# A change to a kernel

A Trainium2 kernel in raw Bass. Each change is traced through the code before it is run; then its result is given, and at the end why.

## The inputs

The reference program's inputs, by name, type and shape:

~~~text
x: float32 [4, 512, 256]
ctx_1024: float32 [4, 512, 256]
g_xattn: float32 [1]
g_ffn: float32 [1]
L0_xattn_Wq: float32 [256, 256]
L0_xattn_bq: float32 [256]
L0_xattn_Wk: float32 [256, 256]
L0_xattn_bk: float32 [256]
L0_xattn_Wv: float32 [256, 256]
L0_xattn_bv: float32 [256]
L0_xattn_Wo: float32 [256, 256]
L0_xattn_bo: float32 [256]
L0_ffn_w_router: float32 [256, 8]
L0_ffn_fc1_w: float32 [8, 256, 512]
L0_ffn_fc2_w: float32 [8, 256, 256]
L0_ffn_gate_w: float32 [256, 512]
L0_ffn_up_w: float32 [256, 512]
L0_ffn_down_w: float32 [512, 256]
~~~

## The kernel

This version passes the check below. Parts that the changes do not touch are left out, as marked.

~~~python
from contextlib import ExitStack
import concourse.bass as bass
from concourse import mybir
P = 128
ALU = mybir.AluOpType
ACT = mybir.ActivationFunctionType
AX = mybir.AxisListType
F32 = mybir.dt.float32
F32R = mybir.dt.float32r
U32 = mybir.dt.uint32
I32 = mybir.dt.int32
def flamingo_layer(nc, x, ctxT, g_xattn, g_ffn, WqT, bq, WkT, bk, WvT, bv, WoT, bo,
                   w_router, fc1_w, fc2_w, gate_w, up_w, down_w, out):
    B, S, D = x.shape
    H = 16
    DK = D // H
    T = B * S
    NT = T // P
    TB = S // P
    DC = D // P
# ... lines 21 to 25 left out
    G = 4
    NG = H // G
    GROUPS = B * NG
    TERMS = 3
    Q_PART = [0, 1, 0]
    K_PART = [0, 0, 1]
    UNIT = 2 * TERMS
    HALF = P // 2
    KS = TERMS * DK
    KM = KS + 2
    VW = 2 * DK
    VS = DK + 1
# ... lines 38 to 50 left out
    q_scr = nc.dram_tensor("q_parts", (B, 2, D, S), F32, kind="Internal").ap()
    k_scr = nc.dram_tensor("k_parts", (B, 2, D, S), F32, kind="Internal").ap()
    TURNED = GROUPS - 2
    r_scr = nc.dram_tensor("o_scales", (TURNED, G, S), F32, kind="Internal").ap()
# ... lines 55 to 60 left out
    with ExitStack() as stack:
        def sb(name, shape, dt=F32):
            return stack.enter_context(nc.sbuf_tensor(name, shape, dt))
        def sem(name):
            return stack.enter_context(nc.semaphore(name))
        def sems(name, n):
            return [sem(f"{name}{i}") for i in range(n)]
        ident = sb("ident", [P, P])
        before = sb("before", [P, P])
        ones = sb("ones", [P, P])
        W = {n: sb(f"w_{n}", [P, DC, D]) for n in "qkvo"}
# ... lines 72 to 92 left out
        minus_half = sb("minus_half", [P, NT])
        with nc.sbuf_tensor("QK", [P, 8192], F32R) as QK:
            pass
        R1 = sb("R1", [P, 8192])
        R2 = sb("R2", [P, 8192])
        R3 = sb("R3", [P, 8192])
        R4 = sb("R4", [P, NT * VROW + 1024])
        PS = stack.enter_context(nc.psum_tensor("PS", [P, 8, 512], F32))
        fc1 = R3[:, :].rearrange("p (c e n) -> p c e n", c=DC, e=E)
        XN = R2[:, 0:2048].rearrange("p (s t d) -> p s t d", s=2, t=TB)
        XNT = R2[:, 2048:4096].rearrange("p (s c n) -> p s c n", s=2, c=DC)
        CT = R2[:, 4096:6144].rearrange("p (s c n) -> p s c n", s=2, c=DC)
        QP = R3[:, 4096:8192].rearrange("p (j a n) -> p j a n", j=4, a=2)
        QS = [QK[:, 1024 * g:1024 * (g + 1)].rearrange("p (h n) -> p h n", h=2) for g in range(NG)]
        KST = [QK[:, 4096 + 1024 * g:4096 + 1024 * (g + 1)].rearrange("p (h n) -> p h n", h=2) for g in range(NG)]
        PT = R2[:, :].rearrange("p (k h n) -> p k h n", k=TB, h=G)
        VA = R4[:, 0:NT * VROW].rearrange("p (t w) -> p t w", t=NT)
        PART = [R3[:, 2560 + 512 * n:2560 + 512 * (n + 1)] for n in range(TB - 1)]
        OT = [R4[:, NT * VROW + 512 * i:NT * VROW + 512 * (i + 1)] for i in range(2)]
        nmax = sb("nmax", [P, 2, G * TB])
        nmax_parts = sb("nmax_parts", [P, 2, 2, G * TB])
        mturned = sb("mturned", [P, 2, 2 * G * TB])
        mparts = sb("mparts", [2 * G * TB, 2, P])
# ... lines 116 to 122 stand in the diff
        H2T = R1[:, 0:4096].rearrange("p (c n) -> p c n", c=DC)
        SG = R2[:, 4096:5120].rearrange("p (s n) -> p s n", s=2)
        HS = R1[:, 4096:8192].rearrange("p (s c n) -> p s c n", s=2, c=IC)
        XG = R4[:, 3072:3072 + UN * DT].rearrange("p (s d) -> p s d", s=UN)
        XGT = R4[:, 768:1536].rearrange("p (s d) -> p s d", s=UN)
        HE = R4[:, 1536:2304].rearrange("p (s d) -> p s d", s=UN)
        HET = R4[:, 2304:3072].rearrange("p (s d) -> p s d", s=UN)
        SE = R2[:, 5120:5888].rearrange("p (s d) -> p s d", s=UN)
        YE = R2[:, 5888:6656].rearrange("p (s d) -> p s d", s=UN)
        FU1 = R2[:, 0:4096].rearrange("p (g c n) -> p g c n", g=UP, c=DC)
        FU2 = R1[:, 4096:6144].rearrange("p (g c n) -> p g c n", g=UP, c=IE // P)
        GA = R3[:, :].rearrange("p (t k d) -> p t k d", t=NT, k=2)
        LG = sb("LG", [P, NT, E])
        mx8 = sb("mx8", [P, NT, 8])
        ix8 = sb("ix8", [P, NT, 8], U32)
        ixf = sb("ixf", [P, NT, 2])
        io8 = sb("io8", [P, E])
        io16 = sb("io16", [P, NT])
        io40 = sb("io40", [P, WHOLE])
        unit_at = sb("unit_at", [P, MIXED])
        unit_io = sb("unit_io", [1, 2, UP * MIXED])
        io4 = sb("io4", [P, UP])
        ecap = sb("ecap", [P, E])
# ... lines 146 to 175 left out
        w_in = {n: sem(f"w_in_{n}") for n in ("q", "k", "v", "o", "router", "shared", "fc1", "fc2", "bias", "small")}
        x_in = sems("x_in", B)
        ct_in = sems("ct_in", 2)
        const_ready, consts, units_io = sem("const_ready"), sem("consts"), sem("units_io")
        fu1_dve, fu1_act, fu2_dve, fu2_act = (sem(n) for n in ("fu1_dve", "fu1_act", "fu2_dve", "fu2_act"))
        scaled = sem("scaled")
        ln_stats, ln_mv, ln_ve, ln_rstd = sem("ln_stats"), sem("ln_mv"), sem("ln_ve"), sem("ln_rstd")
        xn_ready, xt_done, xnt_ready = sem("xn_ready"), sem("xt_done"), sem("xnt_ready")
        qk_done, v_done = sem("qk_done"), sem("v_done")
        wq_scaled = sem("wq_scaled")
        high_ready, low_ready, full_ready = sem("high_ready"), sem("low_ready"), sem("full_ready")
        qp_out = sems("qp_out", 4)
        va_ready = sem("va_ready")
        bv_ready, bvo_done, bo_scaled = sem("bv_ready"), sem("bvo_done"), sem("bo_scaled")
        va_ones = sem("va_ones")
        ld_group = sems("ld_group", NG)
        kones = sem("kones")
        smax_done, max_ready = sems("smax_done", 2), sem("max_ready")
        high_max, split_ready, turned_max, m_ready = sem("high_max"), sem("split_ready"), sem("turned_max"), sem("m_ready")
        m_in = sems("m_in", 2)
        summed = sem("summed")
        st_done, exp_done, pv_done, sums_out = sems("st_done", 2), sem("exp_done"), sem("pv_done"), sem("sums_out")
        ot_t, rden_ready, ctx_ready = sem("ot_t"), sem("rden_ready"), sem("ctx_ready")
        ctx_in = sems("ctx_in", 2)
        den_in, scale_out = sems("den_in", 2), sems("scale_out", 2)
        scale_ready, scale_in, ctx_scaled = sem("scale_ready"), sems("scale_in", 2), sem("ctx_scaled")
        ct_t, wo_done, x1_ready = (sem(n) for n in ("ct_t", "wo_done", "x1_ready"))
        ctt_ready, h2t_ready = sems("ctt_ready", DC), sems("h2t_ready", DC)
        wr_zero, lt_done, lt_ready = sem("wr_zero"), sem("lt_done"), sem("lt_ready")
        tg_bo_ready, x_biased = sem("tg_bo_ready"), sem("x_biased")
        h2_ready, h2_t, lg_done, lg_ready = (sem(n) for n in ("h2_ready", "h2_t", "lg_done", "lg_ready"))
        dve_route, chosen, ranked, placed = sem("dve_route"), sem("chosen"), sem("ranked"), sem("placed")
        counted, table_ready, gap_ready, exp_sc = sem("counted"), sem("table_ready"), sem("gap_ready"), sem("exp_sc")
        tokens_in, token_of, dest_ready, combined = (sem(n) for n in ("tokens_in", "token_of", "dest_ready", "combined"))
        zero_ready, zero_out, padded, scattered = sem("zero_ready"), sem("zero_out"), sem("padded"), sem("scattered")
        gu_done, silu_ready, hs_ready, down_done, base_ready = (sem(n) for n in ("gu_done", "silu_ready", "hs_ready", "down_done", "base_ready"))
        xg_in = sems("xg_in", UN)
        xg_t, xgt_ready, h1_done, se_ready, he_ready, he1 = (sem(n) for n in ("xg_t", "xgt_ready", "h1_done", "se_ready", "he_ready", "he1"))
        he_t, het_ready, y_done, y_ready = (sem(n) for n in ("he_t", "het_ready", "y_done", "y_ready"))
        y_out = sems("y_out", UN)
        ga_in = sems("ga_in", B)
        tile_ready, out_done = sem("tile_ready"), sem("out_done")
        block = stack.enter_context(nc.Block())
        def wait(eng, s, n):
            if not isinstance(n, int) or n > 0:
                eng.wait_ge(s, n)
        def mixed(j):
            return j in MIXED_AT
        def rows_in(j):
            return sum(16 * UP if mixed(i) else 16 for i in range(j % UN, j + 1, UN))
        def table_column(j):
# ... lines 227 to 229 left out
        STEPS = GROUPS * TB
# ... lines 231 to 250 left out
        def ring_bank(*name):
            return (TURN_OF[name] + 2) % 4
        def pairs_at(i, kt):
            first = EARLY + TB * (TB * i + kt)
            return [n for n in range(first, first + TB, 2) if n < GROUPS * G * TB]
        BE = B - 2
        COMBINED = ((0, 0, 0, 8), (2, 2, 2, 2))
        TAIL = TB * GROUPS - 6
# ... lines 259 to 287 left out
        def ctt(b, c):
            n = DC * b + c
            return CTX[:, n, :] if n < TURNED // 2 else CTT
        def times(i):
            return 16 * (i // 2 + 1)
        def pack_heads(queue, i, heads, done):
            for j in heads:
                at = G * DK * (i % 2) + DK * j
                queue.dma_start(CTX[at:at + DK, i // 2, :], OT[i % 2][P // G * j:P // G * j + DK, :]).then_inc(done[i % 2], 16)
        @block.sync
        def _(sp):
            sp.dma_start(CT[:, 0, :, :], ctxT[:, 0:S].rearrange("(c p) n -> p c n", p=P)).then_inc(ct_in[0], 16)
            sp.dma_start(W["k"][:, :, :], WkT.rearrange("(c p) n -> p c n", p=P)).then_inc(w_in["k"], 16)
            sp.dma_start(W["q"][:, :, :], WqT.rearrange("(c p) n -> p c n", p=P)).then_inc(w_in["q"], 16)
            sp.dma_start(CT[:, 1, :, :], ctxT[:, S:2 * S].rearrange("(c p) n -> p c n", p=P)).then_inc(ct_in[1], 16)
# ... lines 303 to 310 left out
            sp.dma_start(W["o"][:, :, :], WoT.rearrange("(c p) n -> p c n", p=P)).then_inc(w_in["o"], 16)
# ... lines 312 to 320 left out
            def load_group(i, pieces=range(UNIT)):
                b, g = divmod(i, NG)
                if i >= NG:
                    for r in range(2):
                        sp.wait_ge(st_done[r], G // 2 * TB * (i - NG + 1))
                else:
                    sp.wait_ge(kones, g + 1)
                rows = slice(g * G * DK, (g + 1) * G * DK)
                for piece in pieces:
                    t, r = divmod(piece, 2)
                    at = slice(HALF * r + t * DK, HALF * r + (t + 1) * DK)
                    sp.dma_start(QS[g][at, :, :].bitcast(F32),
                                 q_scr[b, Q_PART[t], rows, :].rearrange("(h r d) n -> r d h n", r=2, d=DK)[r])\
                      .then_inc(ld_group[g], 16)
                    sp.dma_start(KST[g][at, :, :].bitcast(F32),
                                 k_scr[b, K_PART[t], rows, :].rearrange("(h r d) n -> r d h n", r=2, d=DK)[r])\
                      .then_inc(ld_group[g], 16)
            def load_max(i):
                sp.wait_ge(m_ready, TB * (i + 1))
                for part in range(2):
                    sp.dma_start(QS[i % NG][KS + part:P:HALF, :, :].bitcast(F32).rearrange("p h n -> p (h n)"),
                                 mparts[G * TB * part:G * TB * (part + 1), i % 2, :]).then_inc(m_in[i % 2], 16)
            def load_sums(i):
                sp.wait_ge(summed, (TB - 1) * (i + 1))
                sp.dma_start(DENS[:, i % 2, :], OT[i % 2][DK:P:P // G, :].rearrange("j (q n) -> j q n", n=G * TB)).then_inc(den_in[i % 2], 16)
            def store_scale(i):
                sp.wait_ge(scale_ready, i + 1)
                sp.dma_start(r_scr[i].rearrange("j (q n) -> (j q) n", n=G * TB), SCALE[:, i % 2, :]).then_inc(scale_out[i % 2], 16)
            def load_scale(i):
# ... lines 350 to 357 stand in the diff
                for c in range(DC):
                    sp.dma_start(fc1[:, c, e, :], fc1_w[e, c * P:(c + 1) * P, :].rearrange("e p n -> p e n"))\
                      .then_inc(w_in["fc1"], 16)
                for c in range(IE // P):
                    sp.dma_start(fc2[:, c, e, :], fc2_w[e, c * P:(c + 1) * P, :].rearrange("e p n -> p e n"))\
                      .then_inc(w_in["fc2"], 16)
            EXPERTS_AT = {GROUPS - NG: (0,), GROUPS - 2: (1, 2)}
            store_parts(0)
            parts_stored(0)
            load_group(0)
            store_parts(1)
            load_group(1)
            store_parts(2)
            load_group(2, range(0, 4))
            load_max(0)
            load_group(2, range(4, UNIT))
            load_group(3)
            store_parts(3)
            for i in range(GROUPS):
                if i and (i + 3) % NG == 0 and i + 3 < GROUPS:
                    parts_stored((i + 3) // NG)
# ... lines 379 to 387 stand in the diff
                    store_scale(i - 2)
                if 0 <= i - 3 < TURNED:
                    load_scale(i - 3)
                if i == GROUPS - NG + 1:
                    for t_, src in ((wgate, gate_w), (wup, up_w), (wdown, down_w)):
                        sp.dma_start(t_[:, :, :], src.rearrange("(c p) n -> p c n", p=P)).then_inc(w_in["shared"], 16)
                    sp.wait_ge(wr_zero, 1)
                    sp.dma_start(wr[:, :, 0:E], w_router.rearrange("(c p) n -> p c n", p=P)).then_inc(w_in["router"], 16)
                if i == 4:
                    parts_stored(B - 1)
                for e in EXPERTS_AT.get(i, ()):
                    load_expert(e)
                if i == GROUPS - 1:
                    sp.wait_ge(zero_ready, 3)
                    sp.dma_start(slot_x[E * CAP:ROWS, :].rearrange("(n p) d -> p n d", p=P),
                                 ZERO[:, :].unsqueeze(1).to_broadcast([P, SPARE, DT])).then_inc(zero_out, 16)
            load_scale(TURNED - 1)
            for e in range(3, E):
                if e == 5:
                    sp.wait_ge(summed, (TB - 1) * GROUPS)
                load_expert(e)
            pad_row = [sp.alloc_register(f"pad_row_{e}") for e in range(E)]
            load_row = [sp.alloc_register(f"load_row_{u}") for u in range(UN)]
# ... lines 411 to 448 left out
            for b in range(B):
                sp.dma_start(GA[:, b * TB:(b + 1) * TB, :, :].rearrange("p t k d -> p t (k d)"),
                             token_y[2 * b * S:2 * (b + 1) * S, :].rearrange("(t p k) d -> p t (k d)", p=P, k=2))\
# ... lines 452 to 462 left out
        def _(pool):
# ... lines 464 to 514 left out
                for k in range(TB):
                    at = slice(32 * k, 32 * (k + 1))
                    nc.gpsimd.tensor_copy(mparts[:, i % 2, at], mturned[at, i % 2, :]).then_inc(m_ready, 1)
                pool.wait_ge(m_ready, TB * (i + 1))
            pool.wait_ge(kones, NG)
            pool.wait_ge(w_in["small"], 64)
            for c in range(DC):
                nc.gpsimd.tensor_scalar(bv_wide[:, c, :], ones[:, :], bv_col[:, c:c + 1], None, ALU.mult).then_inc(bv_ready, 1)
            pool.wait_ge(bv_ready, DC)
            pool.wait_ge(scaled, 3)
            nc.gpsimd.tensor_scalar(tg_bo[:, :], bo_row[:, :], tg[:, 0:1], None, ALU.mult).then_inc(bo_scaled, 1)
            pool.wait_ge(bo_scaled, 1)
            def rest_of_parts(b, j):
                pool.wait_ge(full_ready, 4 * (b - 2) + j + 1)
                pool.wait_ge(low_ready, 4 * b + j)
                nc.gpsimd.tensor_tensor(QP[:, j, 1, :], QP[:, j, 1, :], QP[:, j, 0, :], ALU.subtract).then_inc(low_ready, 1)
            def rstd_second(b):
                pool.wait_ge(ln_ve, B + b + 1)
                sl = slice(b * TB, (b + 1) * TB)
                nc.gpsimd.tensor_tensor(rstd[:, sl], var_eps[:, sl], minus_half[:, sl], ALU.pow).then_inc(ln_rstd, 1)
                pool.wait_ge(wo_done, 2 * (b + 1))
                nc.gpsimd.iota(CH[:, sl, D], [[2 * P, TB]], base=2 * P * TB * b, channel_multiplier=2,
                               allow_small_or_imprecise_dtypes=True).then_inc(tokens_in, 1)
            def scale_context(n):
# ... lines 539 to 545 stand in the diff
                for t in (b * TB + n for n in tiles):
                    for k in range(2):
                        nc.gpsimd.indirect_dma_start(slot_x, bass.IndirectOffsetOnAxis(ap=pos[:, t, k:k + 1], axis=0),
                                                     CH[:, t, :], None).then_inc(scattered, 16)
            nc.gpsimd.memset(taken[:, E:E + 1], 0.0).then_inc(units_io, 1)
            nc.gpsimd.iota(io4[:, :], [[UR, UP]], base=0, channel_multiplier=0,
                           allow_small_or_imprecise_dtypes=True).then_inc(units_io, 1)
            for g in range(UP):
                pool.wait_ge(units_io, 2 + g)
                nc.gpsimd.iota(unit_at[UR * g:UR * (g + 1), :], [[UP, MIXED]], base=g, channel_multiplier=0,
                               allow_small_or_imprecise_dtypes=True).then_inc(units_io, 1)
            pool.wait_ge(units_io, 2 + UP)
            nc.gpsimd.iota(unit_io[:, 0, :], [[1, UP * MIXED]], base=0, channel_multiplier=0,
                           allow_small_or_imprecise_dtypes=True).then_inc(units_io, 1)
            nc.gpsimd.iota(unit_io[:, 1, :], [[UR, UP * MIXED]], base=0, channel_multiplier=0,
                           allow_small_or_imprecise_dtypes=True).then_inc(units_io, 1)
            pool.wait_ge(units_io, 4 + UP)
            for b in (2, 3):
                for j in range(4):
                    if b == 3 and j == 1:
                        split_max(0)
                        pool.wait_ge(low_ready, 4 * b + j)
                        max_rows(0)
                    rest_of_parts(b, j)
            pool.wait_ge(xn_ready, NT)
            pool.wait_ge(tg_bo_ready, 1)
            def bias_x(tiles):
                for t in tiles:
                    nc.gpsimd.tensor_tensor(X[:, t, :], X[:, t, :], tg_bo[:, :], ALU.add).then_inc(x_biased, 1)
            def pack_out(i):
                pool.wait_ge(summed, (TB - 1) * (i + 1))
                pack_heads(pool, i, (0, 1, 2, 3), ctx_in)
            def add_part(i, kt):
                pool.wait_ge(sums_out, TB * i + kt + 1)
                pool.wait_ge(summed, (TB - 1) * i + kt - 1)
                nc.gpsimd.tensor_tensor(OT[i % 2], OT[i % 2], PART[kt - 1], ALU.add).then_inc(summed, 1)
            for i in range(TURNED + 1):
                if i:
                    add_part(i - 1, 3)
                split_max(i + 1)
                max_rows(i + 1)
                if i:
# ... lines 588 to 598 stand in the diff
            scale_context(TURNED // 2 - 2)
            add_part(TURNED, 2)
            add_part(TURNED, 3)
            rstd_second(1)
            scale_context(TURNED // 2 - 1)
            add_part(TURNED + 1, 1)
            add_part(TURNED + 1, 2)
            add_part(TURNED + 1, 3)
            scatter(0, (0,))
            rstd_second(2)
            scatter(0, (1, 2, 3))
            scatter(1, (0, 1))
            rstd_second(3)
            scatter(1, (2, 3))
            for b in range(2, B):
                scatter(b)
            for j in range(SLOTS):
                pool.wait_ge(dest_ready, j + 1)
                pool.wait_ge(y_ready, j + 1)
                nc.gpsimd.indirect_dma_start(token_y, bass.IndirectOffsetOnAxis(ap=dest[:, j:j + 1], axis=0),
                                             YE[:, j % UN, :], None).then_inc(y_out[j % UN], 16)
        @block.scalar
        def _(act):
            act.dma_start(W["v"][:, :, :], WvT.rearrange("(c p) n -> p c n", p=P)).then_inc(w_in["v"], 16)
# ... lines 623 to 625 left out
            def v_copy(b, at_bank, h):
                act.wait_ge(v_done, 2 * b + h + 1)
                at = slice(b * TB + 2 * h, b * TB + 2 * h + 2)
                nc.scalar.copy(VA[:, at, 0:H * VS].rearrange("p t (h w) -> p t h w", w=VS)[:, :, :, 0:DK],
                               at_bank.rearrange("p (t h w) -> p t h w", t=2, w=DK)).then_inc(va_ready, 1)
            act.wait_ge(va_ones, 1)
            v_copy(0, PS[:, v_bank(0, 0), :], 0)
            v_copy(0, PS[:, v_bank(0, 1), :], 1)
# ... lines 634 to 638 left out
            for c in range(DC):
                nc.scalar.activation(W["q"][:, c, :], W["q"][:, c, :], ACT.Copy, scale=0.25).then_inc(wq_scaled, 1)
            def xnt_copy(b):
                if b >= 2:
                    act.wait_ge(qk_done, 4 * (b - 1))
# ... lines 644 to 648 left out
            def first_part(b, j):
                act.wait_ge(qk_done, 4 * b + j + 1)
# ... lines 651 to 657 left out
            def load_context(b):
                act.wait_ge(v_done, 2 * (b - 1))
                act.dma_start(CT[:, b % 2, :, :], ctxT[:, b * S:(b + 1) * S].rearrange("(c p) n -> p c n", p=P)).then_inc(ct_in[b % 2], 16)
            for b in range(B):
                if b == 2:
                    for h in range(2):
                        v_copy(b, PS[:, v_bank(b, h), :], h)
# ... lines 665 to 670 left out
                if b == 0:
                    xnt_copy(0)
                    v_copy(1, PS[:, v_bank(1, 0), :], 0)
                if 0 < b < B - 1:
                    xnt_copy(b + 1)
                first_part(b, 2)
                first_part(b, 3)
                if b == 0:
                    xnt_copy(1)
                if b == 0:
                    v_copy(1, PS[:, v_bank(1, 1), :], 1)
            def sums_copy(n):
                i, kt = divmod(n, TB)
                act.wait_ge(pv_done, n + 1)
                if kt == 0 and 2 <= i < TURNED + 2:
                    act.wait_ge(ctx_in[i % 2], G * times(i - 2))
                    act.wait_ge(den_in[i % 2], times(i - 2))
                if kt and i:
                    act.wait_ge(summed, (TB - 1) * (i - 1) + kt)
                nc.scalar.copy(PART[kt - 1] if kt else OT[i % 2], PS[:, ring_bank("sums", n), :]).then_inc(sums_out, 1)
            def h2t_first(b):
                act.wait_ge(h2_t, 2 * b + 1)
                nc.scalar.copy(H2T[:, 0, b * S:(b + 1) * S], PS[:, bank("h2_t", b, 0), :]).then_inc(h2t_ready[0], 1)
            for i in range(GROUPS):
                for kt in range(TB):
                    for j in range(G):
                        act.wait_ge(st_done[j % 2], G // 2 * (TB * i + kt) + j // 2 + 1)
                        if i:
# ... lines 699 to 710 stand in the diff
            def silu(b, c):
                n = IC * b + c
                act.wait_ge(gu_done, n + 1)
                if n >= 2:
                    act.wait_ge(hs_ready, n - 1)
                nc.scalar.activation(SG[:, n % 2, :], PS[:, gu_bank(n, 0), :], ACT.Silu).then_inc(silu_ready, 1)
            silu(0, 0)
            silu(0, 1)
            h2t_first(2)
            silu(0, 2)
            silu(0, 3)
            h2t_first(3)
            for b in range(1, BE):
                for c in range(IC):
                    silu(b, c)
                if b == 1:
                    act.wait_ge(gap_ready, 1)
                    nc.scalar.activation(sc[:, 1, :], sc[:, 0, :], ACT.Exp).then_inc(exp_sc, 1)
            act.wait_ge(xg_t, 1)
            nc.scalar.copy(XGT[:, 0, :], PS[:, 0, 0:D]).then_inc(xgt_ready, 1)
            def hidden_copy(j, u):
                act.wait_ge(he_t, j + 1)
# ... lines 733 to 749 left out
            for j in range(SLOTS):
                u = j % UN
                act.wait_ge(h1_done, j + 1)
                wait(act, he_ready, j - UN + 1)
# ... lines 754 to 770 left out
        def _(dve):
# ... lines 772 to 780 left out
            def normalise(b, n0, dst, ready):
                dve.wait_ge(ln_rstd, n0 + b + 1)
                for t in range(TB):
                    tt = b * TB + t
                    nc.vector.tensor_scalar(dst(t), X[:, tt, :], mv[:, tt, 0:1], rstd[:, tt:tt + 1],
                                            ALU.subtract, ALU.mult).then_inc(ready, 1)
# ... lines 787 to 835 left out
            def scale_of(i):
# ... lines 837 to 839 left out
                nc.vector.reciprocal(SCALE[:, i % 2, :], DENS[:, i % 2, :]).then_inc(scale_ready, 1)
            def denominators(i):
# ... lines 842 to 845 left out
                nc.vector.reciprocal(rden[:, i % 2, :, :], o[:, :, :, DK]).then_inc(rden_ready, 1)
            def head_out(i):
                dve.wait_ge(rden_ready, i - TURNED + 1)
                o = PS[:, 7, :].rearrange("p (q h w) -> p q h w", q=TB, h=G)
                nc.vector.tensor_tensor(
                    LAST[:, :, (i - TURNED) * G * DK:(i - TURNED + 1) * G * DK].rearrange("p q (h w) -> p q h w", h=G),
                    o[:, :, :, 0:DK], rden[:, i % 2, :, :].unsqueeze(3).to_broadcast([P, TB, G, DK]),
                    ALU.mult).then_inc(ctx_ready, 1)
            def bias_row():
                dve.wait_ge(bo_scaled, 1)
                dve.wait_ge(bvo_done, 1)
                nc.vector.scalar_tensor_tensor(out=tg_bo[:, :], in0=PS[:, 3, 0:D], scalar=tg[:, 0:1], in1=tg_bo[:, :],
                                               op0=ALU.mult, op1=ALU.add).then_inc(tg_bo_ready, 1)
# ... lines 859 to 861 left out
            def residual(b, halves=(0, 1)):
                dve.wait_ge(x_biased, TB * (b + 1))
                for h in halves:
                    dve.wait_ge(wo_done, 2 * b + h + 1)
                    tt = slice(b * TB + 2 * h, b * TB + 2 * h + 2)
                    nc.vector.scalar_tensor_tensor(out=X[:, tt, :], in0=PS[:, bank("wo", b, h), :].rearrange("p (t d) -> p t d", t=2),
                                                   scalar=tg[:, 0:1], in1=X[:, tt, :], op0=ALU.mult, op1=ALU.add)\
# ... lines 869 to 872 left out
            def h2t_second(b):
                dve.wait_ge(h2_t, 2 * b + 2)
                for r in range(2):
                    dve.wait_ge(st_done[r], G // 2 * TB * (GROUPS - 1 + b // 2))
                nc.vector.tensor_copy(H2T[:, 1, b * S:(b + 1) * S], PS[:, bank("h2_t", b, 1), :]).then_inc(h2t_ready[1], 1)
# ... lines 878 to 887 left out
            def hidden(b, c):
# ... lines 889 to 892 left out
                nc.vector.tensor_tensor(HS[:, b % 2, c, :], SG[:, n % 2, :], PS[:, gu_bank(n, 1), :], ALU.mult)\
                    .then_inc(hs_ready, 1)
            def shared_out(b, h):
                dve.wait_ge(down_done, 2 * b + h + 1)
                tt = slice(b * TB + 2 * h, b * TB + 2 * h + 2)
                nc.vector.scalar_tensor_tensor(out=X[:, tt, :], in0=PS[:, 6 + h, :].rearrange("p (t d) -> p t d", t=2),
                                               scalar=tg[:, 1:2], in1=X[:, tt, :], op0=ALU.mult, op1=ALU.add)\
                    .then_inc(base_ready, 1)
            def shared_tile(t):
                dve.wait_ge(down_done, 2 * (B - 1) + t + 1)
                nc.vector.scalar_tensor_tensor(out=X[:, NT - TB + t, :], in0=PS[:, down_bank(B - 1, t), 0:D],
                                               scalar=tg[:, 1:2], in1=X[:, NT - TB + t, :], op0=ALU.mult, op1=ALU.add)\
# ... lines 905 to 915 left out
            def choose(b):
# ... lines 917 to 923 left out
                step(nc.vector.tensor_tensor(OH[:, sl, :, :], io8[:, :].unsqueeze(1).unsqueeze(1).to_broadcast([P, TB, 2, E]),
                                             ixf[:, sl, :].unsqueeze(3).to_broadcast([P, TB, 2, E]), ALU.is_equal))
# ... lines 926 to 933 left out
            def place(b):
                sl = slice(b * TB, (b + 1) * TB)
                dve.wait_ge(ranked, b + 1)
                step(nc.vector.tensor_tensor(RK[:, :, :], PS[:, bank("rank", b), 0:TB * E].rearrange("p (t e) -> p t e", t=TB),
                                             ecap[:, :].unsqueeze(1).to_broadcast([P, TB, E]), ALU.add))
                step(nc.vector.tensor_tensor(PM[:, sl, :, :], OH[:, sl, :, :],
                                             RK[:, :, :].unsqueeze(2).to_broadcast([P, TB, 2, E]), ALU.mult))
# ... lines 941 to 943 left out
            def tabulate():
                dve.wait_ge(counted, 1)
                total = PS[:, bank("count", 0), 0:E]
                step(nc.vector.tensor_tensor(cnt_gt[:, :, :], total.unsqueeze(2).to_broadcast([P, E, NT]),
                                             io16[:, :].unsqueeze(1).to_broadcast([P, E, NT]), ALU.is_ge))
                nc.vector.tensor_tensor(pad[:, :], PS[0:1, bank("count", 0), 0:E], ecap[0:1, :], ALU.add).then_inc(table_ready, 1)
                step(nc.vector.tensor_reduce(tl[:, 0, :], cnt_gt[:, :, :], AX.X, ALU.add))
                many([nc.vector.scalar_tensor_tensor(out=rest_of[:, :], in0=tl[:, 0, :], scalar=-float(P), in1=total,
                                                     op0=ALU.mult, op1=ALU.add),
                      nc.vector.tensor_scalar(hop[:, 0, :], tl[0:1, 0, :], -float(P), float(CAP), ALU.mult, ALU.add)])
                summed(tl)
                step(nc.vector.tensor_tensor(ge[:, 0, 0:WHOLE, :], io40[:, :].unsqueeze(2).to_broadcast([P, WHOLE, E]),
                                             tl[:, 3, :].unsqueeze(1).to_broadcast([P, WHOLE, E]), ALU.is_ge))
                many([nc.vector.tensor_tensor(ge[0:1, 1, 0:WHOLE, :], ge[0:1, 0, 0:WHOLE, :],
                                              hop[:, 0, :].unsqueeze(1).to_broadcast([1, WHOLE, E]), ALU.mult),
                      nc.vector.tensor_reduce(eidf[:, 0:WHOLE], ge[:, 0, 0:WHOLE, :], AX.X, ALU.add)])
                step(nc.vector.tensor_reduce(rowf[:, 0:WHOLE], ge[0:1, 1, 0:WHOLE, :], AX.X, ALU.add))
                nc.vector.scalar_tensor_tensor(out=row[:, :], in0=io40[0:1, :], scalar=float(P), in1=rowf[:, 0:WHOLE],
                                               op0=ALU.mult, op1=ALU.add).then_inc(table_ready, 1)
# ... lines 963 to 967 left out
            def tabulate_units():
                dve.wait_ge(units_io, 4 + UP)
                dve.wait_ge(table_ready, 3)
                many([nc.vector.tensor_tensor(rest_gt[:, :, :], rest_of[:, :].unsqueeze(2).to_broadcast([P, E, UP]),
                                              io4[:, :].unsqueeze(1).to_broadcast([P, E, UP]), ALU.is_gt),
                      nc.vector.tensor_scalar(capped[:, :], tl[:, 3, :], float(WHOLE), float(P), ALU.min, ALU.mult)])
# ... lines 974 to 976 left out
                step(nc.vector.scalar_tensor_tensor(out=un[:, 2, :], in0=tl[:, 0, :], scalar=float(UP), in1=un[:, 1, :],
                                                    op0=ALU.mult, op1=ALU.add))
                step(nc.vector.scalar_tensor_tensor(out=un[:, 0, :], in0=taken[:, 0:E], scalar=-1.0 / UR, in1=un[:, 2, :],
                                                    op0=ALU.mult, op1=ALU.add))
                many([nc.vector.tensor_scalar(hop[:, 1, :], un[0:1, 0, :], -float(UR), float(CAP), ALU.mult, ALU.add),
# ... lines 982 to 984 left out
                many([nc.vector.tensor_tensor(gem[:, :, :], unit_at[:, :].unsqueeze(2).to_broadcast([P, MIXED, E]),
                                              un[:, 3, :].unsqueeze(1).to_broadcast([P, MIXED, E]), ALU.is_ge),
                      nc.vector.tensor_tensor(ge[0:1, 0, :, :], unit_io[:, 0, :].unsqueeze(2).to_broadcast([1, UP * MIXED, E]),
                                              un[0:1, 3, :].unsqueeze(1).to_broadcast([1, UP * MIXED, E]), ALU.is_ge)])
                many([nc.vector.tensor_reduce(eidf[:, WHOLE:SLOTS], gem[:, :, :], AX.X, ALU.add),
                      nc.vector.tensor_reduce(ueidf[:, :], ge[0:1, 0, :, :], AX.X, ALU.add),
                      nc.vector.tensor_tensor(ge[0:1, 1, :, :], ge[0:1, 0, :, :],
                                              hop[:, 0, :].unsqueeze(1).to_broadcast([1, UP * MIXED, E]), ALU.mult)])
# ... lines 993 to 1030 left out
            for i in range(GROUPS):
                for kt in range(TB):
                    pairs = pairs_at(i, kt)
                    for h in range(2):
                        for n in pairs[h:h + 1]:
                            two_max(n)
                        if kt == 1 and h == 1 and i + 1 < GROUPS:
                            turn_max(i + 1)
                        if kt == (1 if i == GROUPS - 1 else 2) and h == 0 and 0 <= i - 2 < TURNED:
# ... lines 1040 to 1046 left out
            denominators(GROUPS - 1)
            head_out(GROUPS - 1)
# ... lines 1049 to 1079 left out
            def scales():
# ... lines 1081 to 1083 left out
                step(nc.vector.tensor_tensor(sc[:, 0, :], sc[:, 1, :], sc[:, 3, :], ALU.mult))
                step(nc.vector.tensor_scalar(scg[:, 0, :], sc[:, 3, :], tg[:, 1:2], None, ALU.mult))
                step(nc.vector.tensor_scalar(scg[:, 1, :], sc[:, 0, :], tg[:, 1:2], None, ALU.mult))
            def slot_result(j):
                u = j % UN
                dve.wait_ge(y_done, j + 1)
                wait(dve, y_out[u], j // UN * 16)
# ... lines 1091 to 1116 left out
            for j in range(SLOTS):
                it, u = divmod(j, UN)
                dve.wait_ge(se_ready, j + 1)
                wait(dve, he_t, j - UN + 1)
                nc.vector.tensor_tensor(HE[:, u, :], SE[:, u, :], PS[:, 1 + u, IE:I2], ALU.mult).then_inc(he_ready, 1)
# ... lines 1122 to 1137 left out
            def combine(t):
                dve.wait_ge(ga_in[t // TB], 16)
                dve.wait_ge(base_ready, 2 * min(t // TB + 1, B - 1))
                nc.vector.scalar_tensor_tensor(out=X[:, t, :], in0=GA[:, t, 0, :], scalar=scg[:, 0, t:t + 1],
                                               in1=X[:, t, :], op0=ALU.mult, op1=ALU.add).then_inc(combined, 1)
                dve.wait_ge(combined, t + 1)
                nc.vector.scalar_tensor_tensor(out=X[:, t, :], in0=GA[:, t, 1, :], scalar=scg[:, 1, t:t + 1],
                                               in1=X[:, t, :], op0=ALU.mult, op1=ALU.add).then_inc(tile_ready, 1)
# ... lines 1146 to 1160 left out
        def _(pe):
# ... lines 1162 to 1175 left out
            def scores_for_max(n):
                i, (h, r, qt), _ = max_tile(n)
                b, g = divmod(i, NG)
                if n % (G * TB) == 0:
                    pe.wait_ge(ld_group[g], 16 * 2 * UNIT * (b + 1))
# ... lines 1181 to 1189 left out
                wait(pe, max_ready, max_user(n))
# ... lines 1191 to 1206 left out
            def value_rows(b, h, tiles=(0, 1)):
# ... lines 1208 to 1213 left out
                for t in (2 * h + n for n in tiles):
                    for c in range(DC):
                        last = mm(PS[:, v_bank(b, h), (t % 2) * D:(t % 2 + 1) * D], CT[:, b % 2, c, t * P:(t + 1) * P],
                                  W["v"][:, c, :], start=(c == 0), stop=(c == DC - 1))
                    if t % 2:
                        last.then_inc(v_done, 1)
            def chunk(b, j):
# ... lines 1221 to 1233 left out
                w, src = (W["k"], CT) if j < 2 else (W["q"], XNT)
# ... lines 1235 to 1237 left out
                last.then_inc(qk_done, 1)
                early_scores(EARLY_J[b][j])
            def bias_product():
# ... lines 1241 to 1243 left out
                for c in range(DC):
                    last = mm(PS[:, 3, 0:D], bv_wide[:, c, :], W["o"][:, c, :], start=(c == 0), stop=(c == DC - 1))
# ... lines 1246 to 1269 left out
            def last_value_rows(h, n):
                if n == 0:
                    turn_free("v", h)
                if n == 0 and h == 0:
                    pe.wait_ge(full_ready, 7)
                t = 2 * h + n
                for c in range(DC):
                    last = mm(PS[:, ring_bank("v", h), n * D:(n + 1) * D], CT[:, (B - 1) % 2, c, t * P:(t + 1) * P],
                              W["v"][:, c, :], start=(c == 0), stop=(c == DC - 1))
                if n:
                    last.then_inc(v_done, 1)
            def values(i, kt):
# ... lines 1282 to 1289 left out
                for j in range(G):
                    last = mm(PS[32 * j:32 * j + VW, ring_bank("sums", n), :], VA[:, b * TB + kt, (g * G + j) * VS:(g * G + j) * VS + VW], PT[:, kt, j, :],
                              start=True, stop=True, tile_position=(0, 32 * j))
                last.then_inc(pv_done, 1)
            def out_transpose(i):
                pe.wait_ge(summed, (TB - 1) * (i + 1))
                pe.wait_ge(max_ready, maxima(G * TB * GROUPS))
                wait(pe, ctx_ready, i - TURNED)
# ... lines 1298 to 1300 left out
            def bank_free(kind, b, part=0):
                n = USERS.index((kind, b, part))
                if n < 3:
                    pe.wait_ge(max_ready, maxima(G * TB * GROUPS))
# ... lines 1305 to 1316 left out
            def last_transpose():
                pe.wait_ge(ctx_ready, GROUPS - TURNED)
# ... lines 1319 to 1322 left out
            def out_projection(b, halves=(0, 1)):
                pe.wait_ge(w_in["o"], 16)
                pe.wait_ge(ctx_scaled, min(DC * (b + 1), TURNED // 2))
                if b == B - 1:
                    pe.wait_ge(ctt_ready[1], 1)
                for h in halves:
                    bank_free("wo", b, h)
                    for t in range(2):
                        for c in range(DC):
                            last = mm(PS[:, bank("wo", b, h), t * D:(t + 1) * D],
                                      ctt(b, c)[:, (2 * h + t) * P:(2 * h + t + 1) * P],
                                      W["o"][:, c, :], start=(c == 0), stop=(c == DC - 1))
# ... lines 1335 to 1343 left out
            def router(b):
# ... lines 1345 to 1348 left out
                for t in range(TB):
                    for c in range(DC):
                        last = mm(PS[32 * t:32 * (t + 1), bank("router", b), 0:P], wr[:, c, :],
                                  H2T[:, c, b * S + t * P:b * S + (t + 1) * P],
# ... lines 1353 to 1377 left out
                    out_projection(2, (1,))
                    h2_transpose(1)
                if n == 5:
                    rank(0)
                    router(1)
            pe.wait_ge(consts, 9)
            for i in range(GROUPS):
                b, g = divmod(i, NG)
                pe.wait_ge(m_in[i % 2], 32 * (i // 2 + 1))
                if i < NG:
                    pe.wait_ge(kones, g + 1)
                def scores(kt, j):
                    n = G * (TB * i + kt) + j
                    if n == 1:
                        pe.wait_ge(tg_bo_ready, 1)
                    if n == 2:
                        pe.wait_ge(full_ready, 8)
                    turn_free("score", TB * i + kt, j)
                    h, r = divmod(j, 2)
                    at = slice(HALF * r, HALF * r + KM)
                    mm(PS[:, ring_bank("score", TB * i + kt, j), :], KST[g][at, h, kt * P:(kt + 1) * P], QS[g][at, h, :],
                       start=True, stop=True).then_inc(st_done[r], 1)
                for kt in range(TB):
# ... lines 1401 to 1411 stand in the diff
                        scores_for_max(n + 1)
                    if i == 0 and kt < 2:
                        last_value_rows(kt, 1)
                    scores(kt, 3)
                    if kt:
                        values(i, kt - 1)
                    elif i:
                        values(i - 1, TB - 1)
                    if kt == 1 and i > TURNED:
                        out_transpose(i - 1)
                    tail(TB * i + kt - TAIL)
            values(GROUPS - 1, TB - 1)
            def gate_or_up(b, c, k):
                n = IC * b + c
                if k == 0:
                    if n == 0:
                        pe.wait_ge(w_in["shared"], 48)
                        pe.wait_ge(exp_done, G * TB * GROUPS)
                    if n == 1:
                        pe.wait_ge(sums_out, STEPS)
                    if c == 0:
                        for d in range(DC):
# ... lines 1434 to 1437 left out
                for d in range(DC):
                    last = mm(PS[:, gu_bank(n, k), :], w[:, d, c * P:(c + 1) * P], H2T[:, d, b * S:(b + 1) * S],
# ... lines 1440 to 1453 left out
            def down(b, open_parts=0):
                for c in range(IC):
                    pe.wait_ge(hs_ready, IC * b + c + 1)
                    if b == 0:
                        pe.wait_ge(ctx_ready, GROUPS - TURNED)
# ... lines 1459 to 1467 left out
            out_transpose(GROUPS - 1)
# ... lines 1469 to 1507 left out
            def transpose_rows(j):
                u = j % UN
                pe.wait_ge(xg_in[u], rows_in(j))
                wait(pe, xgt_ready, j)
# ... lines 1512 to 1514 left out
            def transpose_hidden(j):
                u = j % UN
                pe.wait_ge(he_ready, j + 1)
                wait(pe, het_ready, j)
# ... lines 1519 to 1521 left out
            def first_product(j):
                u = j % UN
                pe.wait_ge(xgt_ready, j + 1)
                wait(pe, he_ready, j - UN + 1)
# ... lines 1526 to 1539 left out
            def second_product(j):
                u = j % UN
                pe.wait_ge(het_ready, j + 1)
                wait(pe, y_ready, j - UN + 1)
# ... lines 1544 to 1595 left out
def kernel(**inputs):
# ... lines 1597 to 1600 left out
    B, S, D = a['x'].shape
    laid = [
        a['x'],
        a['ctx_1024'].reshape(B * S, D).T,
# ... lines 1605 to 1616 left out
    args.append(nc.dram_tensor("out_dram", (B, S, D), F32, kind="ExternalOutput").ap())
# ... lines 1618 to 1620 left out
~~~

## The check

Each version is built for the chip and then run in the instruction-level simulator with its race detector on. The run must end, and the outputs must be finite and agree with the reference within bounds. A version can fail by a data race, a semaphore race, a deadlock, NaN or inf, wrong values, a read of memory that it has not written, or a refusal by the build. The simulator fills memory that was never written with NaN and refuses most reads of bytes that still belong to an earlier tile. The race detector takes semaphore waits and drains, with what follows from them, as order. Queue order serves between TensorE's matmuls and transposes, except in the row-tile case below; on another engine it does not order a compute instruction's write after an earlier compute instruction's read, whatever the distance. It also counts as data races, when nothing orders them, two engines on one PSUM bank and 32-partition quadrant, reads included; two matmuls from different row tiles of one tiling mode into one bank and quadrant; and two Pool instructions in which different Q7 cores both read or both write the same 16 partitions, the cores being counted from each operand's start partition. A wait on an engine's compute instruction covers its earlier compute instructions. Most reads of SBUF or PSUM bytes last written under another tensor's name are refused, padding included.

## Change 1, to the kernel above

~~~diff
--- before.py
+++ after.py
@@ -116,7 +116,7 @@
         rden = sb("rden", [P, 2, TB, G])
         DENS = sb("DENS", [P, 2, G * TB])
         SCALE = sb("SCALE", [P, 2, G * TB])
-        SCALES = W["v"][:, :, :].rearrange("p c d -> p (c d)")
+        SCALES = [W[n][:, :, :].rearrange("p c d -> p (c d)") for n in "vq"]
         CTX = CH[:, :, :].rearrange("p t d -> p (t d)")[:, 24:24 + TURNED // 2 * S].rearrange("p (n s) -> p n s", s=S)
         LAST = W["k"][:, :, :].rearrange("p c d -> p (c d)").rearrange("p (q w) -> p q w", q=TB)
         CTT = R4[:, 0:512]
@@ -350,8 +350,10 @@
                 sp.wait_ge(scale_out[i % 2], times(i))
                 if i == 0:
                     sp.wait_ge(v_done, 2 * B)
-                wait(sp, ctx_scaled, i // 2)
-                sp.dma_start(SCALES[64 * (i % 2):64 * (i % 2 + 1), :],
+                if i == 2:
+                    sp.wait_ge(qk_done, 4 * B)
+                wait(sp, ctx_scaled, i // 2 - 1)
+                sp.dma_start(SCALES[i // 2 % 2][64 * (i % 2):64 * (i % 2 + 1), :],
                              r_scr[i].unsqueeze(1).to_broadcast([G, DK, S])).then_inc(scale_in[i % 2], 16)
             def load_expert(e):
                 e = slice(e, e + 1)
@@ -379,9 +381,11 @@
                 if 0 < i and i + 3 < GROUPS:
                     load_group(i + 3, (0, 1))
                     sp.wait_ge(exp_done, G * (TB * i + 1))
-                    load_group(i + 3, range(2, UNIT))
+                    load_group(i + 3, (2, 3))
                 if i + 1 < GROUPS:
                     load_max(i + 1)
+                if 0 < i and i + 3 < GROUPS:
+                    load_group(i + 3, (4, 5))
                 if 0 <= i - 1 < TURNED:
                     load_sums(i - 1)
                 if 0 <= i - 2 < TURNED:
@@ -539,7 +543,7 @@
                 for h in range(2):
                     pool.wait_ge(ctx_in[h], 16 * G * (n + 1))
                     pool.wait_ge(scale_in[h], 16 * (n + 1))
-                nc.gpsimd.tensor_tensor(CTX[:, n, :], CTX[:, n, :], SCALES, ALU.mult).then_inc(ctx_scaled, 1)
+                nc.gpsimd.tensor_tensor(CTX[:, n, :], CTX[:, n, :], SCALES[n % 2], ALU.mult).then_inc(ctx_scaled, 1)
             def scatter(b, tiles=(0, 1, 2, 3)):
                 pool.wait_ge(tokens_in, 2 + b)
                 pool.wait_ge(placed, b + 1)
@@ -588,11 +592,11 @@
                     pack_out(i - 1)
                 else:
                     bias_x(range(4))
+                if i >= 5 and i % 2:
+                    scale_context((i - 5) // 2)
                 if i < 12:
                     bias_x(range(4 + i, 5 + i))
                 add_part(i, 1)
-                if i >= 5 and i % 2:
-                    scale_context((i - 5) // 2)
                 if i < TURNED:
                     add_part(i, 2)
             rstd_second(0)
@@ -699,12 +703,12 @@
                             act.wait_ge(pv_done, TB * (i - 1) + kt + 1)
                         if i == 0 and kt == 2 and j == 2:
                             act.wait_ge(v_done, 2 * B)
+                        if i == 0 and kt < 2 and j == 3:
+                            v_copy(B - 1, PS[:, ring_bank("v", kt), :], kt)
                         nc.scalar.activation(PT[:, kt, j, :], PS[:, ring_bank("score", TB * i + kt, j), :], ACT.Exp).then_inc(exp_done, 1)
                         n = TB * i + kt - TAIL
                         if j == 3 and n in (2, 4):
                             h2t_first(n // 2 - 1)
-                    if i == 0 and kt < 2:
-                        v_copy(B - 1, PS[:, ring_bank("v", kt), :], kt)
                     if TB * i + kt:
                         sums_copy(TB * i + kt - 1)
             sums_copy(STEPS - 1)
@@ -1401,11 +1405,11 @@
                     pairs = pairs_at(i, kt)
                     scores(kt, 0)
                     scores(kt, 1)
+                    if i == 0 and kt < 2:
+                        last_value_rows(kt, 0)
                     for n in pairs[0:1]:
                         scores_for_max(n)
                         scores_for_max(n + 1)
-                    if i == 0 and kt < 2:
-                        last_value_rows(kt, 0)
                     scores(kt, 2)
                     for n in pairs[1:2]:
                         scores_for_max(n)
~~~

### Trace

1. Hunks in order.
 - `SCALES` becomes two [P, 512] views, of `W["v"]` and `W["q"]`.
 - `load_scale`: at i == 2 it gains a wait on `qk_done`; the `ctx_scaled` wait drops from `i // 2` to `i // 2 - 1`; the destination is `SCALES[i // 2 % 2]`; the semaphore is still `scale_in[i % 2]`.
 - SP loop: pieces (4, 5) of `load_group(i + 3)` move behind `load_max(i + 1)`.
 - `scale_context` reads `SCALES[n % 2]`.
 - Pool loop: `scale_context` moves ahead of `bias_x` and `add_part(i, 1)`.
 - ScalarE: `v_copy(B - 1, ...)` moves ahead of the exp at j = 3.
 - TensorE: `last_value_rows(kt, 0)` moves ahead of the first pair of `scores_for_max`.

2. Sizes. `[G, DK, S]` lands on 64 partitions, so G = 4 gives DK = 16 and D = 256. DC = 2, and a W row of 512 floats equals S, so S = 512 and TB = 4. `range(B)` with b in (2, 3) and `BE = B - 2` agree with B = 4. NG = 4, GROUPS = 16, TURNED = 14, giving 7 pairs n = i // 2. Both views hold [128, 512] fp32, so shapes fit and no space is added.

3. Does the DMA into `W["q"]` meet a projection still reading it? Its first writer is i = 2, after `sp.wait_ge(qk_done, 4 * B)` = 16. `chunk(b, j)` ends with `last.then_inc(qk_done, 1)`, four per batch, so 16 covers every q and k product. i = 3 follows on the same issuing sequencer. The pool reads all 128 rows only after both `scale_in` waits, so both 64-row halves have a writer, under one tensor name. This one closes, provided `scale_in` means what it says.

4. Is the buffer reused too soon? Pair n uses buffer n % 2, whose former reader is `scale_context(n - 2)`, the (n - 1)th increment of `ctx_scaled`. The wait is n - 1: i = 4 waits for 1, i = 12 waits for 5; i = 0 to 3 wait for nothing, because `wait` skips n ≤ 0. The bytes are protected by `wait(sp, ctx_scaled, i // 2 - 1)`.

5. The semaphore was not doubled with the buffer. Every even i increments `scale_in[0]` by 16 and every odd i `scale_in[1]`. `scale_context(n)` waits `pool.wait_ge(scale_in[h], 16 * (n + 1))`. Can the DMA of pair n + 1 be in flight while that of pair n is unfinished?
 - Formerly i = 2n + 2 waited `ctx_scaled` ≥ n + 1, which the pool posts only after seeing `scale_in` ≥ 16(n + 1). One DMA per semaphore was in flight.
 - Now i = 2n + 2 waits `ctx_scaled` ≥ n, which proves only that `scale_in` reached 16n, that is pair n - 1. For n = 0, i = 2 waits for nothing there.

6. Does another wait on SP order them? SP issues `load_scale(0)` in loop trip 3 and `load_scale(2)` in trip 5. Waits between:
 - trip 4: `exp_done`, `load_max(5)` on `m_ready`, `load_sums(3)` on `summed` ≥ 12, `store_scale(2)` on `scale_ready` ≥ 3, `load_scale(1)` on `scale_out[1]`;
 - trip 5: `exp_done`, `load_max(6)` on `m_ready` ≥ 28, `load_sums(4)` on `summed` ≥ 15, `store_scale(3)`, then `scale_out[0]` ≥ 32 and `qk_done`.

 In pool trip 5, `add_part(4, 3)` gives `summed` 15 and `max_rows(6)` gives `m_ready` 28, both ahead of `scale_context(0)` in that trip. `scale_out` counts stores to `r_scr`, not loads from it. No printed wait here follows from `scale_in[0]` ≥ 16.

7. A middle trip, n = 3: `load_scale(6)` is in SP trip 9 and `load_scale(8)` in trip 11. The latter waits `ctx_scaled` ≥ 3, meaning scale contexts 0 to 2, thus `scale_in[0]` ≥ 48. Pool trip 11 waits 64 for n = 3. Increments 49 to 64 may come from i = 6 or i = 8. At the last, i = 12 waits `ctx_scaled` ≥ 5, while pair 5 (i = 10) needs the pool's sixth; the same gap. The Trainium skill's DMA page states that completion is not FIFO per issuing engine, and that two in-flight DMAs sharing a semaphore can let a wait pass early. The shared queue therefore does not help.

8. Does `ctx_in` show the same pattern harmlessly? Packs i and i + 2 share `ctx_in[i % 2]`, but ScalarE's `sums_copy` waits `ctx_in[i % 2]` ≥ `G * times(i - 2)` before refilling `OT`, and pack i waits on `summed` after that. Those increments are chained. No equivalent reader of `scale_in` is printed except `scale_context`.

9. Moved pool call: can `scale_context(n)` at pool trip 2n + 5 block the work that feeds it? It needs `load_scale(2n + 1)`, from SP trip 2n + 4. That trip needs `m_ready` from pool trip 2n + 4, `summed` from the start of trip 2n + 5 at most, exps of group 2n + 4, `st_done` of the groups before it, `scale_ready` ≥ 2n + 3, `scale_out[1]` and, for n ≥ 2, `ctx_scaled` ≥ n - 1. None needs `add_part(2n + 5, 1)`. No cycle.

10. Moved loads: pieces (4, 5) of group i + 3 now depend on `m_ready` for group i + 1. PE waits `ld_group` in full when its max scores reach that group. `EARLY` is on lines left out, so the lead cannot be counted; the printed lines show no cycle. Counts per group remain 12 DMAs.

11. ScalarE and TensorE moves: `last_value_rows(kt, 1)` stands before `scores(kt, 3)`, so `v_done` is reachable before the exp at j = 3 wants its score. `last_value_rows(kt, 0)` still stands between scores 1 and 2, so its place in that sequence is unchanged. `turn_free` is left out.

12. Ranking: the buffer ranges and new operands hold, and no deadlock shows. The fault is the pair of unordered increments on `scale_in[h]`, already present at n = 0 against n = 1: the wait for 16 can be met by either DMA. Any data hazard on `SCALES` is a consequence of that same ambiguous wait. The forecast is a semaphore race.

Verdict before the run: it fails with a semaphore race (chance of passing: 9 in 100).

### Result

The version failed with a semaphore race.

~~~text
SemaphoreRace: SP (I-307) increments semaphore 176:scale_in0 from 16 to 32 and is not ordered after Pool (I-1490)'s wait for it >= 16, which can be met by SP (I-242) (incremented it to 16) and also by this update: on hardware the wait may pass after either.
~~~

## Trying a fix

Steps 5 to 7 found it: scale_in0's 0-to-16 increment (I-242) and 16-to-32 increment (I-307) are load_scale(0) and load_scale(2); Pool's wait for 16 (I-1490) is scale_context(0)'s. Giving each buffer half its own semaphore is one cure; restoring the old ctx_scaled wait instead would undo the double buffering.

~~~diff
--- before.py
+++ after.py
@@ -199,5 +199,5 @@
         ctx_in = sems("ctx_in", 2)
         den_in, scale_out = sems("den_in", 2), sems("scale_out", 2)
-        scale_ready, scale_in, ctx_scaled = sem("scale_ready"), sems("scale_in", 2), sem("ctx_scaled")
+        scale_ready, scale_in, ctx_scaled = sem("scale_ready"), sems("scale_in", 4), sem("ctx_scaled")
         ct_t, wo_done, x1_ready = (sem(n) for n in ("ct_t", "wo_done", "x1_ready"))
         ctt_ready, h2t_ready = sems("ctt_ready", DC), sems("h2t_ready", DC)
@@ -355,5 +355,5 @@
                 wait(sp, ctx_scaled, i // 2 - 1)
                 sp.dma_start(SCALES[i // 2 % 2][64 * (i % 2):64 * (i % 2 + 1), :],
-                             r_scr[i].unsqueeze(1).to_broadcast([G, DK, S])).then_inc(scale_in[i % 2], 16)
+                             r_scr[i].unsqueeze(1).to_broadcast([G, DK, S])).then_inc(scale_in[i % 4], 16)
             def load_expert(e):
                 e = slice(e, e + 1)
@@ -543,5 +543,5 @@
                 for h in range(2):
                     pool.wait_ge(ctx_in[h], 16 * G * (n + 1))
-                    pool.wait_ge(scale_in[h], 16 * (n + 1))
+                    pool.wait_ge(scale_in[2 * (n % 2) + h], 16 * (n // 2 + 1))
                 nc.gpsimd.tensor_tensor(CTX[:, n, :], CTX[:, n, :], SCALES[n % 2], ALU.mult).then_inc(ctx_scaled, 1)
             def scatter(b, tiles=(0, 1, 2, 3)):
~~~

For i = 2n + h, i % 4 equals 2 * (n % 2) + h, and its count is 16 * (n // 2 + 1). The next increment there, from i + 4, waits for ctx_scaled of n + 1, hence after scale_context(n) saw its count. Two semaphores are added; from number 176 the printed list likely stays below 256. The remaining risks are a left-out wait on scale_in and a hidden fault in the moved calls around turn_free. Chance of passing: 83 in 100.

The patched version passed the check.

The run confirms that the three patched lines end the race and that the two added semaphores fit the build; the patched version was not run on a chip. The patch cures the fault: all four buffer halves signal separately, no wait is added, and the second buffer with its relaxed `ctx_scaled` wait stays. It gives up two more semaphores. The reordered hunks passed only together, so none of them is proven alone.

## Why change 1 failed

The rule that decides is the detector's: an increment that a wait did not count must be ordered after that wait, or after the increments it counted. Before the change, `wait(sp, ctx_scaled, i // 2)` supplied that order with the same two semaphores.

The Trainium skill's DMA page describes how two DMAs in flight on one semaphore can do harm: a later DMA's early increments can fill the count before the earlier data lands. Change 1 was not run on a chip.

The trace in hindsight. The forecast was right. Step 5 decided it, by seeing that the `ctx_scaled` wait was relaxed while `scale_in[i % 2]` kept two semaphores; step 6 then found no printed wait that orders the pair.

Step 6's list of waits is incomplete: it omits the `st_done` waits in `load_group`, `parts_stored(B - 1)` at the end of trip 4 and `parts_stored(2)` in trip 5. The `st_done` waits do not follow from the Pool wait; the body of `parts_stored` is left out, but the message shows that it gave no such order.

Step 12 is too wide where it gives the fault for both h already at n = 0. For h = 1 the next increment is that of `load_scale(2n + 3)`. SP issues it in trip 2n + 6, behind `load_max(2n + 7)`. The `m_ready` count which that waits for comes from Pool trip 2n + 6, after `scale_context(n)` in trip 2n + 5, so `scale_in[1]` is ordered for n = 0 to 4. By the printed lines only its last pair is open: `load_scale(TURNED - 1)` against `scale_context(5)`. The message names `scale_in0` alone.

Step 10 leaves the `EARLY` lead uncounted and step 11 leaves `turn_free` unseen. The failing run settles neither doubt. The patched version keeps the reordered loads, the moved `last_value_rows` and the moved `v_copy`, and passed with them, so the check finds no fault in them together.

To carry over. When a buffer is doubled and the producer's wait on the consumer is relaxed by one use, check that every increment which the consumer's wait does not count is still ordered after that wait, or after the increments it counts. Where nothing orders it, give the DMAs that can be in flight together separate completion semaphores. A shared one may have been safe only through the wait that was relaxed.
